# A change to a kernel

A Trainium2 kernel in raw Bass. Each change is traced through the code before it is run; then its result is given, and at the end why.

## The inputs

From the reference program:

~~~python
kernel_name = 'mk_early_fusion_d1_tok_img768_r4_d3c0bb'
~~~

The reference program's inputs, by name, type and shape:

~~~text
x: float32 [16, 3, 224, 224]
txt: float32 [16, 128, 192]
L0_tok_W: float32 [192, 768]
L0_tok_b: float32 [192]
L0_tok_class_token: float32 [192]
L0_tok_pos_emb: float32 [197, 192]
L0_attn_sc_token: float32 [1, 196, 192]
L0_attn_W_qkv: float32 [192, 576]
L0_attn_W_proj: float32 [192, 192]
L0_attn_b_proj: float32 [192]
L0_ffn_gate_w: float32 [8, 192]
L0_ffn_w1: float32 [8, 192, 768]
L0_ffn_b1: float32 [8, 768]
L0_ffn_w2: float32 [8, 768, 192]
L0_ffn_b2: float32 [8, 192]
~~~

## The kernel

This version passes the check below. Parts that the changes do not touch are left out, as marked.

~~~python
import concourse.bass as bass
from concourse import mybir
from contextlib import ExitStack
import numpy as np
F32 = mybir.dt.float32
F32R = mybir.dt.float32r
I32 = mybir.dt.int32
U32 = mybir.dt.uint32
ALU = mybir.AluOpType
ACT = mybir.ActivationFunctionType
AX = mybir.AxisListType
B, CH, IMG, P = 16, 3, 224, 16
G = IMG // P
D, H, DH = 192, 12, 16
TXT = 128
SC = 196
NPATCH = G * G
N = NPATCH + 1 + TXT
NP = N + 1
ROWS = [NPATCH // 2, NPATCH // 2 + 1, TXT]
FIRST = [0, ROWS[0], ROWS[0] + ROWS[1]]
NT = 3
SCR = SC // 2
KD = D // 2
HG = 4
NG = H // HG
KC5 = NT + 2
PX = 8
E, HID, TOPK = 8, 768, 2
T = B * N
BLK = 256
NBLK = (T * TOPK + E * (BLK - 1)) // BLK
REG = T + BLK
XROWS = E * REG + BLK
ROW = D + 1
SCALE = float(DH) ** -0.5
LN_EPS = 1e-5
SKIP = 1 << 20
KMAX, KEXP = 126, 128
QK_SLOTS = (10, 11, 12, 14)
UNITS = [23, 25, 26, 27, 29, 30, 31, 32, 33, 35, 37, 38, 39, 41, 43, 44, 45, 47]
def has(b):
    return not isinstance(b, int) or 0 <= b < B
def wait(eng, sem, value):
    if isinstance(value, int) and value <= 0:
        return
    eng.wait_ge(sem, value)
def hold(eng):
    eng.nop(nofuse=True)
def unit_at(i, s):
    for b, slot in ((i + 1, s + 30), (i + 2, s)):
        if slot in UNITS and has(b):
            return b, UNITS.index(slot)
    return None
def wait_nearest(eng, candidates):
    for b, sem, value in candidates:
        if has(b):
            wait(eng, sem, value)
            return
def run_steps(eng, step):
    for i in (-2, -1, 0):
        step(i, i % 2)
    with eng.Fori(1, B - 4, 2) as i:
        step(i, 1)
        step(i + 1, 0)
    for i in range(B - 3, B + 1):
        step(i, i % 2)
def build(nc, x, txt, tok_w, tok_b, cls, pos, sc_tok, w_qkv, w_proj, b_proj, gate_w, w1, b1, w2, b2, out, stop=None):
    eq_d = nc.dram_tensor("eq_d", [2, 2, 2, H, DH, NP], F32, kind="Internal").ap()
    em_d = nc.dram_tensor("em_d", [2, 2, H, NP], F32, kind="Internal").ap()
    ec_d = nc.dram_tensor("ec_d", [2, H, DH, SC], F32, kind="Internal").ap()
    xs_d = nc.dram_tensor("xs_d", [XROWS, ROW], F32, kind="Internal").ap()
    ys_d = nc.dram_tensor("ys_d", [TOPK * T, D], F32, kind="Internal").ap()
    keep = ExitStack()
    sb = lambda st, name, shape, dt=F32: st.enter_context(nc.sbuf_tensor(name, shape, dt))
    pb = lambda st, name, shape: st.enter_context(nc.psum_tensor(name, shape, F32))
    sem = lambda st, name: st.enter_context(nc.semaphore(name))
# ... lines 78 to 81 left out
        base = sb(keep, "base", [128, NT + 1, E])
# ... lines 83 to 89 left out
            ut = sb(attend, "ut", [128, 128])
            ones = sb(attend, "ones", [128, 128])
# ... lines 92 to 112 left out
def dump(nc, sem, hs, out):
    with ExitStack() as st:
        done = sem(st, "dbg_done")
        block = st.enter_context(nc.Block())
        @block.sync
        def _(sp):
            store_rows(sp, out, hs, done)
            sp.wait_ge(done, 16 * 4 * B)
def store_rows(sp, out, hs, done):
    for b in range(B):
        sp.dma_start(out[b, 1:1 + ROWS[0], :], hs[0:ROWS[0], b, 0, :]).then_inc(done, 16)
        sp.dma_start(out[b, 1 + ROWS[0]:1 + NPATCH, :], hs[0:ROWS[0], b, 1, :]).then_inc(done, 16)
        sp.dma_start(out[b, 0:1, :], hs[ROWS[0]:ROWS[1], b, 1, :]).then_inc(done, 16)
        sp.dma_start(out[b, NPATCH + 1:N, :], hs[0:TXT, b, 2, :]).then_inc(done, 16)
def setup(nc, sb, pb, sem, t):
    hs, ident, base = t["hs"], t["ident"], t["base"]
    wp, posb, wqkv, wpj, gt, ut, ones = (t[k] for k in "wp posb wqkv wpj gt ut ones".split())
    iota8, halfneg, ids, qs, ko, kc, va, vc, xt = (t[k] for k in "iota8 halfneg ids qs ko kc va vc xt".split())
    x, ec_d = t["x"], t["ec_d"]
    with ExitStack() as st:
# ... lines 133 to 146 left out
        JOBS = PX + 1 + 2 + 2 + 2
# ... lines 148 to 181 left out
        def _(pool):
            pool.memset(ident[:, :], 0.0).then_inc(zeroed, 1)
            pool.memset(ut[:, :], 0.0).then_inc(zeroed, 1)
            pool.wait_ge(zeroed, 2)
            pool.affine_select(out=ident[:, :], in_=ident[:, :], compare_op=ALU.not_equal, fill=1.0, base=0,
# ... lines 187 to 189 left out
            pool.iota(iota8[:, :], pattern=[[1, E]], base=0, channel_multiplier=0,
                      allow_small_or_imprecise_dtypes=True).then_inc(made, 1)
            pool.iota(base[:, 0, :], pattern=[[REG, E]], base=0, channel_multiplier=0,
                      allow_small_or_imprecise_dtypes=True).then_inc(made, 1)
            for tile in range(NT):
                pool.iota(ids[:, tile, :], pattern=[[T, TOPK]], base=FIRST[tile], channel_multiplier=1,
                          allow_small_or_imprecise_dtypes=True).then_inc(made, 1)
            pool.memset(halfneg[:, :], -0.5).then_inc(made, 1)
            for p in range(2):
# ... lines 199 to 279 left out
        def _(dve):
# ... lines 281 to 290 left out
            for c in range(2):
                dve.wait_ge(hi_done, c + 1)
                dve.tensor_tensor(kcs[:, 1, c, :], ps[(PX + 3 + c) % 4][0:KD, 0:SC], kcs[:, 0, c, :].bitcast(F32),
                                  ALU.subtract).then_inc(summed, 1)
            dve.wait_ge(summed, 4)
def attention(nc, sb, pb, sem, t):
    hs, gw, ident, base = t["hs"], t["gw"], t["ident"], t["base"]
    wp, posb, wqkv, wpj, gt, ut, ones = (t[k] for k in "wp posb wqkv wpj gt ut ones".split())
    iota8, halfneg, ids, qs, ko, kc, va, vc, xt, img = (t[k] for k in "iota8 halfneg ids qs ko kc va vc xt img".split())
    x, eq_d, em_d, xs_d = t["x"], t["eq_d"], t["em_d"], t["xs_d"]
    with ExitStack() as st:
# ... lines 302 to 308 left out
        mxp = sb(st, "mxp", [128, NT * H, 2])
        negm = sb(st, "negm", [128, NT, H])
        negm2 = sb(st, "negm2", [128, NT, 2, H])
# ... lines 312 to 319 left out
        rs2 = sb(st, "rs2", [128, NT])
        top = sb(st, "top", [128, NT, E])
        topi = sb(st, "topi", [128, NT, E], U32)
        topf = sb(st, "topf", [128, NT, TOPK])
        msk = sb(st, "msk", [128, NT, TOPK, E])
        both = sb(st, "both", [128, NT, E])
        ex = sb(st, "ex", [128, NT, E])
        zsum = sb(st, "zsum", [128, NT])
        den = sb(st, "den", [128, NT])
        place = sb(st, "place", [128, NT, E])
        pick = sb(st, "pick", [128, NT, TOPK, E])
        slotf = sb(st, "slotf", [128, NT, TOPK])
        slot = sb(st, "slot", [128, NT, TOPK], I32)
        ps_s = [pb(st, f"ps_s{i}", [128, 512]) for i in range(3)]
        ps_m = [pb(st, f"ps_m{i}", [128, 512]) for i in range(3)]
        ps_o = pb(st, "ps_o", [128, 512])
        ps_j = pb(st, "ps_j", [128, 512])
        S = {}
        for n in """img_in patch_done patch_used ln1_stat ln1_mv ln1_eps ln1_rstd xh_done xt_done xt_copied
                    qk_done qk_hi qk_split eq_out q_in k_in v_done v_copied
                    mx_filled mx_read mx_comb m_split mt_done mt_copied em_out m_in
                    st_filled exp_done pv_done ot_copied ot_turned rec_done on_done on_turned o2_copied
                    proj_done h2_done ln2_stat ln2_mv ln2_eps ln2_rstd xa_done xa_copied ids_next x2t_done x2t_copied
                    logit_done top_done topi_done topf_done msk_done both_done prefix_done base_step place_done
                    pick_done slotf_done slot_done ex_sub ex_done z_done den_a den_done rden_done gw_done
                    sent cleared""".split():
# ... lines 346 to 349 left out
        def _(sp):
            def load_image(b):
                for h in range(2):
                    for c in range(CH):
                        src = x[b, c].rearrange("(g y) w -> y g w", y=P)
                        r = h * CH * P + c * P
                        sp.dma_start(img[r:r + P, :, 0:IMG - PX * h], src[:, :, PX * h:IMG]).then_inc(S["img_in"], 16)
            def expand(b, par, g):
                hh = slice(HG * g, HG * g + HG)
                for qk, dst, order in ((0, qs[par], (0, 0, 1)), (1, ko[par], (0, 1, 0))):
                    for s, hl in enumerate(order):
                        sp.dma_start(dst[DH * s:DH * s + DH, hh, :].bitcast(F32),
                                     eq_d[par, qk, hl, hh].rearrange("h d n -> d h n")).then_inc(g_in[qk][g], 16)
            def step(i, par):
# ... lines 364 to 386 left out
                if has(i + 1):
                    wait(sp, S["mt_copied"], i + 2)
                    hold(sp)
                    sp.dma_start(em_d[1 - par].rearrange("l h n -> (l h) n"), mr[:, :].bitcast(F32)).then_inc(S["em_out"], 16)
# ... lines 391 to 405 left out
            def rstd(b, mv, rs, mv_done, eps_done, rstd_done):
                wait(pool, mv_done, 3 * b + 3)
                hold(pool)
                pool.tensor_scalar(rs[:, :], mv[:, :, 1], LN_EPS, None, ALU.add).then_inc(eps_done, 1)
                wait(pool, eps_done, b + 1)
                hold(pool)
                pool.tensor_tensor(rs[:, :], rs[:, :], halfneg[:, :], ALU.pow).then_inc(rstd_done, 1)
# ... lines 413 to 436 left out
        def _(act):
            def step(i, par):
                for s in range(30):
# ... lines 440 to 449 left out
                    if s in (3, 13, 23):
                        b, g = (i - 1, 2) if s == 3 else (i, s // 10 - 1)
                        if has(b):
                            wait(act, S["pv_done"], 15 * b + 5 * g + 5)
                            wait(act, S["ot_turned"], 3 * b + g)
                            act.activation(ots[:, :], ps_o[:, 0:N], ACT.Copy).then_inc(S["ot_copied"], 1)
                    if s in (8, 9) and has(i + 2):
                        c = s - 8
                        wait(act, S["xt_done"], 2 * (i + 2) + c + 1)
                        act.activation(xt[par][:, c, 0:N], ps_j[0:KD, 0:N], ACT.Copy).then_inc(S["xt_copied"], 1)
                    if s in (6, 7) and has(i - 1):
                        c = s - 6
                        wait(act, S["on_turned"], 2 * (i - 1) + c + 1)
                        wait(act, S["proj_done"], 2 * (i - 1))
                        act.activation(o2t[0:KD, c, :], ps_j[0:KD, 0:N], ACT.Copy).then_inc(S["o2_copied"], 1)
                    if s == 19 and has(i + 1):
                        b = i + 1
                        wait(act, S["mt_done"], b + 1)
                        wait(act, S["em_out"], 16 * b)
                        act.activation(mr[:, 0:N], ps_j[0:2 * H, 0:N], ACT.Copy).then_inc(S["mt_copied"], 1)
                    if s in (20, 21) and has(i - 1):
                        c = s - 20
                        wait(act, S["x2t_done"], 2 * (i - 1) + c + 1)
                        wait(act, S["logit_done"], i - 1)
                        act.activation(x2t[:, c, :], ps_j[0:KD, 0:N], ACT.Copy).then_inc(S["x2t_copied"], 1)
                    if s in QK_SLOTS and has(i + 2):
                        j = QK_SLOTS.index(s)
                        wait(act, S["qk_done"], 4 * (i + 2) + j + 1)
                        wait(act, S["eq_out"], 64 * (i + 2))
                        act.activation(qp[:, j // 2, 0, j % 2, :], ps_j[0:KD, 0:NP], ACT.Copy).then_inc(S["qk_hi"], 1)
                    if s == 24 and has(i - 1):
                        wait(act, S["ex_sub"], i)
# ... lines 482 to 493 left out
        def _(pe):
            def patches(i, tile, lo, hi_):
                for p in range(lo, hi_):
                    last = pe.matmul(ps_j[0:ROWS[0], tile * D:(tile + 1) * D],
                                     img[:, 7 * tile:7 * tile + 7, :].rearrange("k g (w q) -> k q (g w)", q=P)[:, p],
                                     wp[:, p, :], start=p == 0, stop=p == PX - 1)
                return last
            def turn(i, src, c, done):
                for tile in range(NT):
                    r = ROWS[tile]
                    last = pe.transpose(ps_j[0:KD, FIRST[tile]:FIRST[tile] + r], src(tile, r, c), ident[0:r, 0:r])
                last.then_inc(done, 1)
            def turn_outputs(b, g):
                pe.wait_ge(S["ot_copied"], 3 * b + g + 1)
                for tile in range(NT):
                    last = pe.transpose(ps_j[:, 128 * tile:128 * tile + 128], ots[:, FIRST[tile]:FIRST[tile] + 128],
                                        ident[:, :])
                last.then_inc(S["ot_turned"], 1)
            def values(i, tiles, par):
                for tile in tiles:
                    r = ROWS[tile]
                    for kd in range(2):
                        last = pe.matmul(ps_j[0:r, (tile % 2) * D:(tile % 2 + 1) * D],
                                         xt[1 - par][:, kd, FIRST[tile]:FIRST[tile] + r], wqkv[:, kd, 2 * D:3 * D],
                                         start=kd == 0, stop=kd == 1)
                last.then_inc(S["v_done"], 1)
# ... lines 520 to 533 left out
            def maxima(b, par, unit, fills):
# ... lines 535 to 539 left out
                for f in fills:
                    n = 3 * unit + f
                    bank = ps_m[n % 3]
                    wait(pe, S["mx_read"], 54 * b + n - 2)
                    for e in ((f,) if f < 2 else (0, 1)):
                        h = HG * g + 2 * pr + e
# ... lines 546 to 551 left out
            def step(i, par):
                for s in range(30):
# ... lines 554 to 568 left out
                    if unit:
                        maxima(unit[0], par if s in UNITS else 1 - par, unit[1], (0, 1))
                    if s < 4 and has(i + 2):
                        if s == 0:
# ... lines 573 to 576 left out
                        if s == 3:
                            last.then_inc(S["patch_done"], 1)
                    if s == 5 and has(i - 1):
                        wait_nearest(pe, [(i + 2, S["patch_used"], i + 3), (i, S["v_copied"], 3 * i + 3),
                                          (i - 1, S["on_done"], 3 * i - 1)])
                        turn_outputs(i - 1, 2)
                    if s in (6, 7) and has(i - 1):
                        c = s - 6
                        if c == 0:
                            pe.wait_ge(S["on_done"], 3 * i)
                        else:
                            pe.wait_ge(S["o2_copied"], 2 * (i - 1) + 1)
                        turn(i, lambda tile, r, c: on[0:r, tile, c * KD:(c + 1) * KD], c, S["on_turned"])
                    if s in (16, 17) and has(i - 1):
# ... lines 591 to 595 left out
                        for tile in (0, 1) if s == 16 else (2,):
                            rr = ROWS[tile]
                            for kd in range(2):
                                last = pe.matmul(ps_j[0:rr, (tile % 2) * D:(tile % 2 + 1) * D],
                                                 o2t[0:KD + kd, kd, FIRST[tile]:FIRST[tile] + rr],
                                                 wpj[0:KD + kd, kd, :], start=kd == 0, stop=kd == 1)
                        last.then_inc(S["proj_done"], 1)
                    if s in (8, 9) and has(i + 2):
                        c = s - 8
                        if c == 0:
                            pe.wait_ge(S["xh_done"], 3 * (i + 2) + 3)
                            wait_nearest(pe, [(i - 1, S["o2_copied"], 2 * i), (i + 2, S["patch_used"], i + 3)])
                        else:
                            pe.wait_ge(S["xt_copied"], 2 * (i + 2) + 1)
                        turn(i, lambda tile, r, c: xh[0:r, tile, c * KD:(c + 1) * KD], c, S["xt_done"])
                    if s in (20, 21) and has(i - 1):
                        c = s - 20
                        if c == 0:
                            pe.wait_ge(S["xa_done"], 3 * i)
                            wait_nearest(pe, [(i + 1, S["mt_copied"], i + 2), (i - 1, S["h2_done"], 3 * i)])
                        else:
                            pe.wait_ge(S["x2t_copied"], 2 * (i - 1) + 1)
                        turn(i, lambda tile, r, c: xa[0:r, tile, 0, c * KD:(c + 1) * KD], c, S["x2t_done"])
                    if s == 15 and has(i):
                        wait_nearest(pe, [(i + 2, S["qk_split"], 4 * (i + 3)), (i - 1, S["o2_copied"], 2 * i)])
                        turn_outputs(i, 0)
                    if s == 22 and has(i - 1):
                        pe.wait_ge(S["x2t_copied"], 2 * (i - 1) + 2)
                        for tile in range(NT):
                            rr = ROWS[tile]
                            for kd in range(2):
                                last = pe.matmul(ps_j[0:rr, tile * E:(tile + 1) * E],
                                                 x2t[:, kd, FIRST[tile]:FIRST[tile] + rr], gt[:, kd, :],
                                                 start=kd == 0, stop=kd == 1)
                        last.then_inc(S["logit_done"], 1)
                    if s in QK_SLOTS and has(i + 2):
                        j = QK_SLOTS.index(s)
                        if j == 0:
                            pe.wait_ge(S["xt_copied"], 2 * (i + 2) + 2)
                        else:
                            pe.wait_ge(S["qk_split"], 4 * (i + 2) + j)
                        for kd in range(2):
                            last = pe.matmul(ps_j[0:KD, 0:NP],
                                             wqkv[:, kd, (j // 2) * D + (j % 2) * KD:(j // 2) * D + (j % 2 + 1) * KD],
                                             xt[par][:, kd, :], start=kd == 0, stop=kd == 1)
                        last.then_inc(S["qk_done"], 1)
                    if s == 24 and has(i - 1):
                        pe.wait_ge(S["both_done"], i)
                        m = both[:, :, :].rearrange("p t e -> p (t e)")
                        pe.matmul(ps_j[:, 0:NT * E], ut[:, :], m, start=True, stop=True)
                        pe.matmul(ps_j[:, NT * E:2 * NT * E], ones[:, :], m, start=True, stop=True)\
                            .then_inc(S["prefix_done"], 1)
                    if s == 19 and has(i + 1):
                        pe.wait_ge(S["m_split"], 2 * (i + 2))
                        wait_nearest(pe, [(i - 1, S["h2_done"], 3 * i), (i, S["on_done"], 3 * i + 1),
                                          (i + 2, S["qk_split"], 4 * (i + 3))])
                        for tile in range(NT):
                            rr = ROWS[tile]
                            last = pe.transpose(ps_j[0:2 * H, FIRST[tile]:FIRST[tile] + rr],
                                                negm2[0:rr, tile, :, :].rearrange("p l h -> p (l h)"), ident[0:rr, 0:rr])
                        last.then_inc(S["mt_done"], 1)
                    if s == 25 and has(i):
                        wait_nearest(pe, [(i - 1, S["place_done"], i), (i + 1, S["mt_copied"], i + 2),
                                          (i, S["on_done"], 3 * i + 1)])
                        turn_outputs(i, 1)
                    if s in (26, 27) and has(i + 1):
                        if s == 26:
                            wait_nearest(pe, [(i, S["on_done"], 3 * i + 2), (i + 1, S["mt_copied"], i + 2)])
                        else:
                            pe.wait_ge(S["v_copied"], 3 * (i + 1) + 2)
# ... lines 666 to 672 left out
                    if unit:
                        maxima(unit[0], par if s in UNITS else 1 - par, unit[1], (2,))
            run_steps(pe, step)
        @block.vector
        def _(dve):
            def stats(b, src, stt, mv, s_stat, s_mv):
                hold(dve)
                for tile in range(NT):
                    r = ROWS[tile]
                    dve.bn_stats(stt[0:r, tile, :], src[0:r, b, tile, :]).then_inc(s_stat, 1)
                for tile in range(NT):
                    r = ROWS[tile]
                    wait(dve, s_stat, 3 * b + tile + 1)
                    hold(dve)
                    dve.bn_aggr(mv[0:r, tile, :], stt[0:r, tile, :]).then_inc(s_mv, 1)
            def maxima(b, unit, fills):
                g, tile, pr = unit // 6, unit % 6 // 2, unit % 2
                r = ROWS[tile]
                if unit == 0 and 0 in fills:
                    wait(dve, S["mx_comb"], b)
                for f in fills:
                    n = 3 * unit + f
                    c = tile * H + HG * g + 2 * pr
                    wait(dve, S["mx_filled"], 54 * b + n + 1)
                    if f < 2:
                        dve.tensor_reduce(mxp[0:r, c + f:c + f + 1, 0], ps_m[n % 3][0:r, 0:N], AX.X, ALU.max)\
                            .then_inc(S["mx_read"], 1)
                    else:
                        dve.tensor_reduce(mxp[0:r, c:c + 2, 1],
                                          ps_m[n % 3][0:r, 0:2 * SC].rearrange("p (e n) -> p e n", e=2),
                                          AX.X, ALU.max).then_inc(S["mx_read"], 1)
            def norm_outputs(b, g):
                o = ps_j[:, 0:NT * 128].rearrange("p (t h c) -> p t h c", t=NT, h=HG)
                wait(dve, S["ot_turned"], 3 * b + g + 1)
                dve.reciprocal(rec[:, :, :], o[:, :, :, DH]).then_inc(S["rec_done"], 1)
                wait(dve, S["rec_done"], 3 * b + g + 1)
                if g == 0:
                    wait(dve, S["on_turned"], 2 * b)
                w = HG * DH
                dve.tensor_tensor(on[:, :, g * w:(g + 1) * w].rearrange("p t (h c) -> p t h c", h=HG), o[:, :, :, 0:DH],
                                  rec[:, :, :].unsqueeze(3).broadcast_to([128, NT, HG, DH]), ALU.mult)\
                    .then_inc(S["on_done"], 1)
            def step(i, par):
                for s in range(30):
# ... lines 717 to 719 left out
                    if s == 4 and has(i + 2):
                        b = i + 2
                        wait(dve, S["patch_done"], b + 1)
                        dve.tensor_tensor(hs[0:ROWS[0], b, 0:2, :],
                                          ps_j[0:ROWS[0], 0:2 * D].rearrange("p (a d) -> p a d", a=2),
                                          posb[0:ROWS[0], :, :], ALU.add).then_inc(S["patch_used"], 1)
                        wait(dve, S["patch_used"], b + 1)
                        wait(dve, S["ln1_rstd"], b)
                        stats(b, hs, st1, mv1, S["ln1_stat"], S["ln1_mv"])
                    if s == 5 and has(i - 1):
                        norm_outputs(i - 1, 2)
                    if s in (16, 17) and has(i - 1):
                        b = i - 1
                        wait(dve, S["proj_done"], 2 * b + s - 15)
                        for tile in (0, 1) if s == 16 else (2,):
                            r = ROWS[tile]
                            dve.tensor_tensor(hs[0:r, b, tile, :], ps_j[0:r, (tile % 2) * D:(tile % 2 + 1) * D],
                                              hs[0:r, b, tile, :], ALU.add).then_inc(S["h2_done"], 1)
                        if s == 17:
# ... lines 739 to 741 left out
                    if s == 6 and has(i + 2):
# ... lines 743 to 745 left out
                        for tile in range(NT):
                            r = ROWS[tile]
                            dve.tensor_scalar(xh[0:r, tile, :], hs[0:r, b, tile, :], mv1[0:r, tile, 0:1],
                                              rs1[0:r, tile:tile + 1], ALU.subtract, ALU.mult).then_inc(S["xh_done"], 1)
                    if s == 19 and has(i - 1):
                        b = i - 1
# ... lines 752 to 754 left out
                        for tile in range(NT):
                            r = ROWS[tile]
                            dve.tensor_scalar(xa[0:r, tile, 0, 0:D], hs[0:r, b, tile, :], mv2[0:r, tile, 0:1],
                                              rs2[0:r, tile:tile + 1], ALU.subtract, ALU.mult).then_inc(S["xa_done"], 1)
                    if s == 15 and has(i):
                        norm_outputs(i, 0)
                    if s == 22 and has(i - 1):
                        b = i - 1
                        wait(dve, S["logit_done"], b + 1)
                        hold(dve)
                        for tile in range(NT):
                            r = ROWS[tile]
                            dve.max(top[0:r, tile, :], ps_j[0:r, tile * E:(tile + 1) * E]).then_inc(S["top_done"], 1)
                        for tile in range(NT):
                            r = ROWS[tile]
                            wait(dve, S["top_done"], 3 * b + tile + 1)
                            hold(dve)
                            dve.max_index(topi[0:r, tile, :], top[0:r, tile, :], ps_j[0:r, tile * E:(tile + 1) * E])\
                                .then_inc(S["topi_done"], 1)
                        wait(dve, S["topi_done"], 3 * b + 3)
                        dve.tensor_copy(topf[:, :, :], topi[:, :, 0:TOPK]).then_inc(S["topf_done"], 1)
                        wait(dve, S["topf_done"], b + 1)
                        full = [128, NT, TOPK, E]
                        dve.tensor_tensor(msk[:, :, :, :], iota8[:, :].unsqueeze(1).unsqueeze(1).broadcast_to(full),
# ... lines 779 to 781 left out
                        dve.tensor_tensor(both[:, :, :], msk[:, :, 0, :], msk[:, :, 1, :], ALU.add)\
                            .then_inc(S["both_done"], 1)
                        dve.tensor_tensor(ex[:, :, :], top[:, :, :], top[:, :, 0:1].broadcast_to([128, NT, E]),
                                          ALU.subtract).then_inc(S["ex_sub"], 1)
                    if s in QK_SLOTS and has(i + 2):
                        j = QK_SLOTS.index(s)
                        wait(dve, S["qk_hi"], 4 * (i + 2) + j + 1)
                        dve.tensor_tensor(qp[:, j // 2, 1, j % 2, :], ps_j[0:KD, 0:NP],
                                          qp[:, j // 2, 0, j % 2, :].bitcast(F32), ALU.subtract)\
                            .then_inc(S["qk_split"], 1)
                    if s == 24 and has(i - 1):
                        b = i - 1
                        wait(dve, S["prefix_done"], b + 1)
                        for tile in range(NT):
                            wait(dve, S["base_step"], 4 * b + tile)
                            dve.tensor_tensor(base[:, tile + 1, :], ps_j[:, (NT + tile) * E:(NT + tile + 1) * E],
                                              base[:, tile, :], ALU.add).then_inc(S["base_step"], 1)
                        wait(dve, S["base_step"], 4 * b + NT)
                        dve.tensor_tensor(place[:, :, :], ps_j[:, 0:NT * E].rearrange("p (t e) -> p t e", t=NT),
                                          base[:, 0:NT, :], ALU.add).then_inc(S["place_done"], 1)
                        wait(dve, S["place_done"], b + 1)
                        dve.tensor_copy(base[:, 0, :], base[:, NT, :]).then_inc(S["base_step"], 1)
                        dve.tensor_tensor(pick[:, :, :, :], msk[:, :, :, :],
                                          place[:, :, :].unsqueeze(2).broadcast_to([128, NT, TOPK, E]), ALU.mult)\
                            .then_inc(S["pick_done"], 1)
                        wait(dve, S["pick_done"], b + 1)
                        dve.tensor_reduce(slotf[:, :, :], pick[:, :, :, :], AX.X, ALU.add).then_inc(S["slotf_done"], 1)
                        wait(dve, S["slotf_done"], b + 1)
                        wait(dve, S["sent"], 96 * b)
                        dve.tensor_copy(slot[:, :, :], slotf[:, :, :]).then_inc(S["slot_done"], 1)
                    if s == 18 and has(i + 1):
                        b = i + 1
                        wait(dve, S["mx_read"], 54 * b + 54)
                        wait(dve, S["mt_done"], b)
                        dve.tensor_reduce(negm[:, :, :].rearrange("p t h -> p (t h)"), mxp[:, :, :], AX.X, ALU.max,
                                          negate=True).then_inc(S["mx_comb"], 1)
                        wait(dve, S["mx_comb"], b + 1)
                        dve.tensor_copy(negm2[:, :, 0, :].bitcast(F32R), negm[:, :, :]).then_inc(S["m_split"], 1)
                        wait(dve, S["m_split"], 2 * b + 1)
                        dve.tensor_tensor(negm2[:, :, 1, :].bitcast(F32R), negm[:, :, :], negm2[:, :, 0, :],
                                          ALU.subtract).then_inc(S["m_split"], 1)
                    if s == 28 and has(i - 1):
                        b = i - 1
                        wait(dve, S["ex_done"], b + 1)
                        dve.tensor_reduce(zsum[:, :], ex[:, :, :], AX.X, ALU.add).then_inc(S["z_done"], 1)
                        wait(dve, S["z_done"], b + 1)
                        dve.scalar_tensor_tensor(out=den[:, :], in0=zsum[:, :], scalar=1e-9, in1=ex[:, :, 1],
# ... lines 829 to 839 left out
                    if unit:
                        maxima(unit[0], unit[1], (2,))
            dve.memset(mxp[:, :, :], 0.0).then_inc(S["cleared"], 1)
            dve.memset(topi[:, :, :], 99).then_inc(S["cleared"], 1)
            dve.memset(top[:, :, :], 0.0).then_inc(S["cleared"], 1)
            dve.memset(mv1[:, :, :], 1.0).then_inc(S["cleared"], 1)
            dve.memset(mv2[:, :, :], 1.0).then_inc(S["cleared"], 1)
            dve.memset(mr[:, N:NP].bitcast(F32), 0.0).then_inc(S["cleared"], 1)
            dve.memset(ones[:, :], 1.0).then_inc(S["cleared"], 1)
            dve.memset(o2t[KD:KD + 1, :, :], 1.0).then_inc(S["cleared"], 1)
            dve.wait_ge(S["cleared"], 8)
            run_steps(dve, step)
            dve.wait_ge(S["gw_done"], B)
def routing(nc, sb, pb, sem, t):
    base, xs_d, table = t["base"], t["xs_d"], t["table"]
    with ExitStack() as st:
# ... lines 856 to 870 left out
        def _(pool):
            pool.memset(zrow[:, :, 0:D], 0.0).then_inc(made, 1)
            pool.iota(zrow[:, :, D:ROW].bitcast(I32), pattern=[[0, 2], [0, 1]], base=SKIP,
                      channel_multiplier=0).then_inc(made, 1)
            pool.iota(start[:, :], pattern=[[REG, E]], base=0, channel_multiplier=0,
                      allow_small_or_imprecise_dtypes=True).then_inc(made, 1)
            pool.iota(iblk[:, :], pattern=[[1, NBLK]], base=0, channel_multiplier=0,
                      allow_small_or_imprecise_dtypes=True).then_inc(made, 1)
        @block.vector
        def _(dve):
            dve.wait_ge(made, 4)
            dve.tensor_copy(nexti[:, :], base[0:1, 0, :]).then_inc(ready, 1)
            dve.tensor_tensor(count[:, :], base[0:1, 0, :], start[:, :], ALU.subtract).then_inc(chain, 1)
            dve.wait_ge(chain, 1)
            dve.tensor_scalar(counti[:, :], count[:, :], float(BLK - 1), None, ALU.add).then_inc(chain, 1)
# ... lines 886 to 901 left out
            dve.tensor_tensor(part[:, :, :], past[:, :, :], skip[:, :].unsqueeze(1).broadcast_to(full), ALU.mult)\
                .then_inc(chain, 1)
            dve.tensor_reduce(tabf[:, 0, :], past[:, :, :], AX.X, ALU.add).then_inc(chain, 1)
            dve.wait_ge(chain, 7 + E)
            dve.tensor_reduce(tabf[:, 1, :], part[:, :, :], AX.X, ALU.add).then_inc(chain, 1)
            dve.wait_ge(chain, 9 + E)
            dve.tensor_scalar(tabf[:, 0, :], tabf[:, 0, :], float(E - 1), None, ALU.min).then_inc(chain, 1)
# ... lines 909 to 916 left out
        def _(sp):
            sp.wait_ge(made, 2)
            sp.dma_start(xs_d[E * REG:XROWS, :].rearrange("(a p) n -> p a n", p=128), zrow[:, :, :]).then_inc(filled, 16)
            sp.wait_ge(ready, 1)
            for e in range(E):
                row = sp.value_load(nexti[0:1, e:e + 1], min_val=e * REG, max_val=e * REG + T)
                sp.dma_start(xs_d[bass.ds(row, BLK), :].rearrange("(a p) n -> p a n", p=128), zrow[:, :, :])\
                    .then_inc(filled, 16)
            sp.wait_ge(filled, 16 * (E + 1))
def experts(nc, sb, pb, sem, t):
    ident, xs_d, ys_d, table = t["ident"], t["xs_d"], t["ys_d"], t["table"]
    HC = HID // 128
    RING = 4
# ... lines 930 to 947 left out
        def after(blk, d=1):
            i, p, uses = blk
            return i + d, (p + d) % RING, uses + (p + d) // RING
        def run_blocks(eng, one):
            for i in range(RING):
                one((i, i, 0))
            turns = NBLK // RING
            with eng.Fori(1, turns - 1) as n:
                for p in range(RING):
                    one((n * RING + p, p, n))
            for i in range(RING * (turns - 1), NBLK):
                one((i, i % RING, i // RING))
# ... lines 960 to 980 left out
            def turn(blk):
                i, p, uses = blk
                wait(pe, x_in[p], 16 * (uses + 1))
                wait(pe, xt_copied, i)
                for c in range(2):
                    for a in range(2):
                        last = pe.transpose(ps_t[0:KD, c * BLK + a * 128:c * BLK + a * 128 + 128],
                                            xb[p][:, a, c * KD:(c + 1) * KD], ident[:, :])
                last.then_inc(xt_done, 1)
# ... lines 990 to 1002 left out
            def down(blk):
                i, p, uses = blk
                wait(pe, w2_in[p], 32 * (uses + 1))
                wait(pe, h_act, 3 * i + 3)
                wait(pe, y_sum, i)
                for a in range(2):
                    for m in range(HC):
                        last = pe.matmul(ps_y[:, a * D:(a + 1) * D], ht[p][:, m, a * 128:(a + 1) * 128],
                                         w2b[p][:, m, :], start=m == 0, stop=m == HC - 1)
                last.then_inc(y_done, 1)
            def one(blk):
                if isinstance(blk[0], int) and blk[0] == 0:
                    turn(blk)
                    up(blk)
                    turn(after(blk))
                    return
                up(blk)
                if not isinstance(blk[0], int) or blk[0] + 1 < NBLK:
                    turn(after(blk))
                down(after(blk, -1))
# ... lines 1023 to 1025 left out
        def _(act):
            def one(blk):
                i, p, uses = blk
                wait(act, y_done, i - RING + 1)
                for m in range(HC // 2):
                    wait(act, h_done, 3 * i + m + 1)
                    act.activation(ht[p][:, 2 * m:2 * m + 2, :], ps_h[p % 2][m][:, :].rearrange("p (m n) -> p m n", m=2),
                                   ACT.Gelu).then_inc(h_act, 1)
            run_blocks(act, one)
        @block.vector
        def _(dve):
            def copy(blk):
                i, p, uses = blk
                wait(dve, xt_done, i + 1)
                wait(dve, h_done, 3 * (i - RING + 1))
                dve.tensor_copy(xbt[p][0:KD, :, :], ps_t[0:KD, :].rearrange("p (c n) -> p c n", c=2)).then_inc(xt_copied, 1)
            def finish(blk):
                i, p, uses = blk
                wait(dve, y_done, i + 1)
                wait(dve, w2_in[p], 32 * (uses + 1))
                wait(dve, y_sent[p], 32 * uses)
                dve.tensor_tensor(yb[p][:, :, :], ps_y[:, 0:2 * D].rearrange("p (a d) -> p a d", a=2),
                                  b2b[p][:, :].unsqueeze(1).broadcast_to([128, 2, D]), ALU.add).then_inc(y_sum, 1)
            def one(blk):
                if isinstance(blk[0], int) and blk[0] == 0:
                    copy(blk)
                    copy(after(blk))
                    return
                if not isinstance(blk[0], int) or blk[0] + 1 < NBLK:
                    copy(after(blk))
                finish(after(blk, -1))
# ... lines 1057 to 1061 left out
        def _(pool):
            def one(blk):
                i, p, uses = blk
                wait(pool, y_sum, i + 1)
                hold(pool)
                for a in range(2):
                    pool.indirect_dma_start(
                        ys_d, bass.IndirectOffsetOnAxis(ap=xb[p][:, a, D:ROW].bitcast(I32), axis=0), yb[p][:, a, :], None,
                        bounds_check=TOPK * T - 1, oob_is_err=False).then_inc(y_sent[p], 16)
            run_blocks(pool, one)
            for p in range(RING):
                pool.wait_ge(y_sent[p], 32 * NBLK // RING)
def combine(nc, sb, pb, sem, t):
    hs, gw, ys_d, out = t["hs"], t["gw"], t["ys_d"], t["out"]
    BUF = 4
# ... lines 1077 to 1082 left out
        def _(sp):
            def load(b, p):
                wait(sp, summed, NT * (b - BUF + 1))
                for tile in range(NT):
                    r = ROWS[tile]
                    rows = ys_d.rearrange("(k n) d -> n k d", k=TOPK)
                    at = b * N + FIRST[tile]
                    sp.dma_start(yl[p][0:r, tile, :, :], rows[bass.ds(at, r)] if not isinstance(b, int) else rows[at:at + r])\
                        .then_inc(y_in[p], 16)
            for b in range(B):
                load(b, b % BUF)
        @block.vector
        def _(dve):
            for b in range(B):
                p = b % BUF
                dve.wait_ge(y_in[p], 48 * (b // BUF + 1))
                for k in range(TOPK):
                    for tile in range(NT):
                        r = ROWS[tile]
                        if k:
                            dve.wait_ge(half, NT * b + tile + 1)
                        dve.scalar_tensor_tensor(out=hs[0:r, b, tile, :], in0=yl[p][0:r, tile, k, :],
                                                 scalar=gw[0:r, b, tile, k:k + 1], in1=hs[0:r, b, tile, :],
                                                 op0=ALU.mult, op1=ALU.add).then_inc(summed if k else half, 1)
        @block.scalar
        def _(act):
            for b in range(B):
                act.wait_ge(summed, NT * b + 2)
                act.dma_start(out[b, 1:1 + ROWS[0], :], hs[0:ROWS[0], b, 0, :]).then_inc(stored, 16)
                act.dma_start(out[b, 1 + ROWS[0]:1 + NPATCH, :], hs[0:ROWS[0], b, 1, :]).then_inc(stored, 16)
                act.dma_start(out[b, 0:1, :], hs[ROWS[0]:ROWS[1], b, 1, :]).then_inc(stored, 16)
                act.wait_ge(summed, NT * b + 3)
                act.dma_start(out[b, NPATCH + 1:N, :], hs[0:TXT, b, 2, :]).then_inc(stored, 16)
            act.wait_ge(stored, 16 * 4 * B)
_INS = ['x', 'txt', 'L0_tok_W', 'L0_tok_b', 'L0_tok_class_token', 'L0_tok_pos_emb', 'L0_attn_sc_token', 'L0_attn_W_qkv',
        'L0_attn_W_proj', 'L0_attn_b_proj', 'L0_ffn_gate_w', 'L0_ffn_w1', 'L0_ffn_b1', 'L0_ffn_w2', 'L0_ffn_b2']
def kernel(**inputs):
# ... lines 1120 to 1125 left out
    for name in _INS:
        a = _np.ascontiguousarray(inputs[name])
        arrays[f"in_{name}_dram"] = a
        args.append(nc.dram_tensor(f"in_{name}_dram", a.shape, _mybir.dt.from_np(a.dtype), kind="ExternalInput").ap())
    res = nc.dram_tensor("out_0_dram", (B, N, D), _mybir.dt.float32, kind="ExternalOutput").ap()
# ... lines 1131 to 1134 left out
~~~

## The check

Each version is built for the chip and then run in the instruction-level simulator with its race detector on. The run must end, and the outputs must be finite and agree with the reference within bounds. A version can fail by a data race, a semaphore race, a deadlock, NaN or inf, wrong values, a read of memory that it has not written, or a refusal by the build. The simulator fills memory that was never written with NaN and refuses most reads of bytes that still belong to an earlier tile.

## Change 1, to the kernel above

~~~diff
--- before.py
+++ after.py
@@ -37,8 +37,8 @@
 LN_EPS = 1e-5
 SKIP = 1 << 20
 KMAX, KEXP = 126, 128
-QK_SLOTS = (10, 11, 12, 14)
-UNITS = [23, 25, 26, 27, 29, 30, 31, 32, 33, 35, 37, 38, 39, 41, 43, 44, 45, 47]
+QK_SLOTS = (11, 12, 13, 14)
+UNITS = [23, 25, 26, 27, 29, 30, 31, 32, 33, 35, 37, 38, 39, 41, 42, 43, 44, 46]
 def has(b):
     return not isinstance(b, int) or 0 <= b < B
 def wait(eng, sem, value):
@@ -334,6 +334,7 @@
         ps_m = [pb(st, f"ps_m{i}", [128, 512]) for i in range(3)]
         ps_o = pb(st, "ps_o", [128, 512])
         ps_j = pb(st, "ps_j", [128, 512])
+        ps_lg = ps_j[:, NT * 128:]
         S = {}
         for n in """img_in patch_done patch_used ln1_stat ln1_mv ln1_eps ln1_rstd xh_done xt_done xt_copied
                     qk_done qk_hi qk_split eq_out q_in k_in v_done v_copied
@@ -453,12 +454,12 @@
                             wait(act, S["pv_done"], 15 * b + 5 * g + 5)
                             wait(act, S["ot_turned"], 3 * b + g)
                             act.activation(ots[:, :], ps_o[:, 0:N], ACT.Copy).then_inc(S["ot_copied"], 1)
-                    if s in (8, 9) and has(i + 2):
-                        c = s - 8
+                    if s in (9, 10) and has(i + 2):
+                        c = s - 9
                         wait(act, S["xt_done"], 2 * (i + 2) + c + 1)
                         act.activation(xt[par][:, c, 0:N], ps_j[0:KD, 0:N], ACT.Copy).then_inc(S["xt_copied"], 1)
-                    if s in (6, 7) and has(i - 1):
-                        c = s - 6
+                    if s in (7, 8) and has(i - 1):
+                        c = s - 7
                         wait(act, S["on_turned"], 2 * (i - 1) + c + 1)
                         wait(act, S["proj_done"], 2 * (i - 1))
                         act.activation(o2t[0:KD, c, :], ps_j[0:KD, 0:N], ACT.Copy).then_inc(S["o2_copied"], 1)
@@ -580,8 +581,8 @@
                         wait_nearest(pe, [(i + 2, S["patch_used"], i + 3), (i, S["v_copied"], 3 * i + 3),
                                           (i - 1, S["on_done"], 3 * i - 1)])
                         turn_outputs(i - 1, 2)
-                    if s in (6, 7) and has(i - 1):
-                        c = s - 6
+                    if s in (7, 8) and has(i - 1):
+                        c = s - 7
                         if c == 0:
                             pe.wait_ge(S["on_done"], 3 * i)
                         else:
@@ -600,8 +601,8 @@
                                                  o2t[0:KD + kd, kd, FIRST[tile]:FIRST[tile] + rr],
                                                  wpj[0:KD + kd, kd, :], start=kd == 0, stop=kd == 1)
                         last.then_inc(S["proj_done"], 1)
-                    if s in (8, 9) and has(i + 2):
-                        c = s - 8
+                    if s in (9, 10) and has(i + 2):
+                        c = s - 9
                         if c == 0:
                             pe.wait_ge(S["xh_done"], 3 * (i + 2) + 3)
                             wait_nearest(pe, [(i - 1, S["o2_copied"], 2 * i), (i + 2, S["patch_used"], i + 3)])
@@ -624,7 +625,7 @@
                         for tile in range(NT):
                             rr = ROWS[tile]
                             for kd in range(2):
-                                last = pe.matmul(ps_j[0:rr, tile * E:(tile + 1) * E],
+                                last = pe.matmul(ps_lg[0:rr, tile * E:(tile + 1) * E],
                                                  x2t[:, kd, FIRST[tile]:FIRST[tile] + rr], gt[:, kd, :],
                                                  start=kd == 0, stop=kd == 1)
                         last.then_inc(S["logit_done"], 1)
@@ -642,8 +643,8 @@
                     if s == 24 and has(i - 1):
                         pe.wait_ge(S["both_done"], i)
                         m = both[:, :, :].rearrange("p t e -> p (t e)")
-                        pe.matmul(ps_j[:, 0:NT * E], ut[:, :], m, start=True, stop=True)
-                        pe.matmul(ps_j[:, NT * E:2 * NT * E], ones[:, :], m, start=True, stop=True)\
+                        pe.matmul(ps_lg[:, 0:NT * E], ut[:, :], m, start=True, stop=True)
+                        pe.matmul(ps_lg[:, NT * E:2 * NT * E], ones[:, :], m, start=True, stop=True)\
                             .then_inc(S["prefix_done"], 1)
                     if s == 19 and has(i + 1):
                         pe.wait_ge(S["m_split"], 2 * (i + 2))
@@ -655,7 +656,7 @@
                                                 negm2[0:rr, tile, :, :].rearrange("p l h -> p (l h)"), ident[0:rr, 0:rr])
                         last.then_inc(S["mt_done"], 1)
                     if s == 25 and has(i):
-                        wait_nearest(pe, [(i - 1, S["place_done"], i), (i + 1, S["mt_copied"], i + 2),
+                        wait_nearest(pe, [(i - 1, S["x2t_copied"], 2 * i), (i + 1, S["mt_copied"], i + 2),
                                           (i, S["on_done"], 3 * i + 1)])
                         turn_outputs(i, 1)
                     if s in (26, 27) and has(i + 1):
@@ -728,6 +729,17 @@
                         stats(b, hs, st1, mv1, S["ln1_stat"], S["ln1_mv"])
                     if s == 5 and has(i - 1):
                         norm_outputs(i - 1, 2)
+                    if s == 17 and has(i + 1):
+                        b = i + 1
+                        wait(dve, S["mx_read"], 54 * b + 54)
+                        wait(dve, S["mt_done"], b)
+                        dve.tensor_reduce(negm[:, :, :].rearrange("p t h -> p (t h)"), mxp[:, :, :], AX.X, ALU.max,
+                                          negate=True).then_inc(S["mx_comb"], 1)
+                        wait(dve, S["mx_comb"], b + 1)
+                        dve.tensor_copy(negm2[:, :, 0, :].bitcast(F32R), negm[:, :, :]).then_inc(S["m_split"], 1)
+                        wait(dve, S["m_split"], 2 * b + 1)
+                        dve.tensor_tensor(negm2[:, :, 1, :].bitcast(F32R), negm[:, :, :], negm2[:, :, 0, :],
+                                          ALU.subtract).then_inc(S["m_split"], 1)
                     if s in (16, 17) and has(i - 1):
                         b = i - 1
                         wait(dve, S["proj_done"], 2 * b + s - 15)
@@ -764,12 +776,12 @@
                         hold(dve)
                         for tile in range(NT):
                             r = ROWS[tile]
-                            dve.max(top[0:r, tile, :], ps_j[0:r, tile * E:(tile + 1) * E]).then_inc(S["top_done"], 1)
+                            dve.max(top[0:r, tile, :], ps_lg[0:r, tile * E:(tile + 1) * E]).then_inc(S["top_done"], 1)
                         for tile in range(NT):
                             r = ROWS[tile]
                             wait(dve, S["top_done"], 3 * b + tile + 1)
                             hold(dve)
-                            dve.max_index(topi[0:r, tile, :], top[0:r, tile, :], ps_j[0:r, tile * E:(tile + 1) * E])\
+                            dve.max_index(topi[0:r, tile, :], top[0:r, tile, :], ps_lg[0:r, tile * E:(tile + 1) * E])\
                                 .then_inc(S["topi_done"], 1)
                         wait(dve, S["topi_done"], 3 * b + 3)
                         dve.tensor_copy(topf[:, :, :], topi[:, :, 0:TOPK]).then_inc(S["topf_done"], 1)
@@ -794,10 +806,10 @@
                         wait(dve, S["prefix_done"], b + 1)
                         for tile in range(NT):
                             wait(dve, S["base_step"], 4 * b + tile)
-                            dve.tensor_tensor(base[:, tile + 1, :], ps_j[:, (NT + tile) * E:(NT + tile + 1) * E],
+                            dve.tensor_tensor(base[:, tile + 1, :], ps_lg[:, (NT + tile) * E:(NT + tile + 1) * E],
                                               base[:, tile, :], ALU.add).then_inc(S["base_step"], 1)
                         wait(dve, S["base_step"], 4 * b + NT)
-                        dve.tensor_tensor(place[:, :, :], ps_j[:, 0:NT * E].rearrange("p (t e) -> p t e", t=NT),
+                        dve.tensor_tensor(place[:, :, :], ps_lg[:, 0:NT * E].rearrange("p (t e) -> p t e", t=NT),
                                           base[:, 0:NT, :], ALU.add).then_inc(S["place_done"], 1)
                         wait(dve, S["place_done"], b + 1)
                         dve.tensor_copy(base[:, 0, :], base[:, NT, :]).then_inc(S["base_step"], 1)
@@ -809,17 +821,6 @@
                         wait(dve, S["slotf_done"], b + 1)
                         wait(dve, S["sent"], 96 * b)
                         dve.tensor_copy(slot[:, :, :], slotf[:, :, :]).then_inc(S["slot_done"], 1)
-                    if s == 18 and has(i + 1):
-                        b = i + 1
-                        wait(dve, S["mx_read"], 54 * b + 54)
-                        wait(dve, S["mt_done"], b)
-                        dve.tensor_reduce(negm[:, :, :].rearrange("p t h -> p (t h)"), mxp[:, :, :], AX.X, ALU.max,
-                                          negate=True).then_inc(S["mx_comb"], 1)
-                        wait(dve, S["mx_comb"], b + 1)
-                        dve.tensor_copy(negm2[:, :, 0, :].bitcast(F32R), negm[:, :, :]).then_inc(S["m_split"], 1)
-                        wait(dve, S["m_split"], 2 * b + 1)
-                        dve.tensor_tensor(negm2[:, :, 1, :].bitcast(F32R), negm[:, :, :], negm2[:, :, 0, :],
-                                          ALU.subtract).then_inc(S["m_split"], 1)
                     if s == 28 and has(i - 1):
                         b = i - 1
                         wait(dve, S["ex_done"], b + 1)
~~~

### Trace

1. The diff, in order.
 - `QK_SLOTS` becomes (11, 12, 13, 14). `UNITS` ends 41, 42, 43, 44, 46 instead of 41, 43, 44, 45, 47.
 - New name `ps_lg = ps_j[:, NT * 128:]`: columns 384 to 511 of `ps_j`.
 - ACT and PE move the `xh` turn to slots 9, 10 (`xt_done`, `xt_copied`) and the `on` turn to 7, 8 (`on_turned`, `o2_copied`).
 - The logit matmuls (s 22) and prefix matmuls (s 24) write `ps_lg`.
 - PE at s 25 waits `x2t_copied` 2*i in place of `place_done` i.
 - DVE runs the maxima combination (`negm`, `negm2`, `mx_comb`, `m_split`) at s 17, not s 18.
 - DVE `max`, `max_index`, the `base` steps and `place` read `ps_lg`.

2. `UNITS` holds 23, 25, 26, 27, 29, 30, 31, 32, 33, 35, 37, 38, 39, 41, 42, 43, 44, 46: 18 entries, so 54 fills per batch, as `54 * b + 54` needs. No s in 23..29 has s+30 in the list, so `unit_at` never has two claims. The last unit, 46, runs at s 16 for b = i+1. DVE issues its fills (0,1) early and fill 2 at the end of s 16, before s 17. The combination at s 17 then waits `mx_read` 54b+54, which comes from earlier instructions on its own queue. No cycle here.

3. Combination at s 17: does `negm2` get overwritten before the previous transpose has read it? `wait(dve, S["mt_done"], b)` covers the transposes of batch b-1, issued at s 19 one step earlier. The two inner waits, `mx_comb` b+1 and `m_split` 2b+1, travelled with the block. PE at s 19 still waits `m_split` 2*(i+2), equal to 2b+2 for b = i+1. For the next batch, unit 0 at s 23 waits `mx_comb` before writing `mxp`. Closed.

4. Moved `on` turn, i = 1: PE s 7 waits `on_done` 3, supplied by DVE's `norm_outputs(0, 2)` at s 5. ACT s 7 waits `on_turned` 1 and copies. PE s 8 waits `o2_copied` 1. PE s 9 waits `xh_done` 12 for batch 3, from DVE s 6, and `o2_copied` 2 from ACT s 8. PE s 10 waits `xt_copied` 7, and s 11 waits `xt_copied` 8. Each wait is met by an earlier slot on another queue. At the end, `has(i+2)` is false and only the `on` chain remains; s 15 then falls back to `o2_copied` 2*i.

5. New `QK_SLOTS` chain, i = 0, batch 2: PE s 11 produces `qk_done` 9, ACT copies `qk_hi` 9, DVE subtracts `qk_split` 9, and PE s 12 waits `qk_split` 9. Slot 12 now also carries unit 42: its fills wait only on `mx_read` of fills three back, from the preceding unit.
 ACT at s 13 first copies `ots`, waiting `pv_done` 5 for g = 0, then does qk j = 2. PE at s 14 depends on that. Could `pv_done` be produced only after PE's s 14 matmul? The slot of the PV matmuls is left out, so no deadlock can be shown from the printed lines.

6. `ps_lg` shape: 512 - 384 = 128 columns. Logits use 0:24 of it and prefixes 0:48, thus 384:432 of `ps_j`. Other printed users stay below, among them `turn` to 325, `turn_outputs` to 384, patches and values to 384, qk to 326. All bytes read by `max`, `max_index`, `base` and `place` are written under the same name first. Slicing is within bounds, and matmul to PSUM with VectorE reads is legal. The view is still one bank: `ps_j` is [128, 512] fp32, 2 KiB per partition.

7. Accumulation bits: prefix matmuls with `start=True` clear bits across the bank. Each group on `ps_j` finishes its kd pair before PE issues another group, so no open group loses bits. Closed.

8. s 22 to s 24: PE writes logits after `x2t_copied` 2*(i-1)+2, so ACT has left the bank. The prefix matmuls wait `both_done` i; DVE reaches that through `topi_done`, `topf_done` and the mask, after its logit reads. Closed for both bytes and bank.

9. s 24 to s 25 is the removed wait. PE issues the prefix matmuls, the second with `.then_inc(S["prefix_done"], 1)`. DVE then reads `ps_lg` in three `base` steps and one `place`, ending with `place_done`. At s 25 PE calls `turn_outputs(i, 1)`, transposing into `ps_j[:, 128 * tile:128 * tile + 128]`, columns 0 to 383, all 128 partitions. Bytes are disjoint, but bank and all four quadrants are the same. What orders PE's writes after DVE's reads?
 - `x2t_copied` 2*i: PE already waited for that value at s 22. It orders nothing new.
 - `ot_copied` 3*i+2: from ACT's s 23 copy, which depends on `pv_done` and `ot_turned` 3i+1. The printed ACT s 23 lines need nothing from DVE's s 24.
 - PE's unit at 25 is unit 1, n = 3 and 4, waiting `mx_read` 54b+1 and 54b+2. Those come from unit 0, which DVE reads at s 23, fills 0 and 1 early in that slot, before s 24.
 - PE's in-order queue orders only its own prefix matmul and transpose.
 So for i = 1 DVE can be reading `ps_j[:, 408:416]` for `base` while PE transposes into columns 0:128.

10. Is disjointness of columns enough? The Trainium skill on PSUM says two engines in the same bank and quadrant at once collide even on disjoint columns: the hardware does not stall, a `PSUM_COLLISION` error is raised, and colliding reads mostly return wrong data. All 128 partitions are involved, so quadrants do not separate them. The pair recurs for i = 1 to B-1, where both `has(i-1)` and `has(i)` hold. At i = 0 there is no prefix, and at i = B no `turn_outputs` at s 25.

11. After s 25, `norm_outputs(i, 1)` is queued on DVE behind the s 24 work, and PE's s 26 waits `on_done` 3*i+2. Later users of the bank therefore come after the place reads. Only the s 25 transposes are exposed.

12. Weighing: the counts, moved turns and moved combination close on printed lines. The one open fault is the PE write beside VectorE reads of the `ps_j` bank once `place_done` no longer stands between them. PE may go ahead as soon as the s 23 copy is in, while DVE still has a chain of four dependent instructions to run. The forecast is an unordered PSUM bank conflict. The remaining doubts are whether the detector counts disjoint columns and whether an unseen wait orders the pair.

Verdict before the run: it fails with a data race (chance of passing: 24 in 100).

### Result

The version failed with a data race.

~~~text
PsumBankConflict: PSUM bank conflict (core 0): PE WRITE(ps_j) and the earlier DVE READ(ps_j) both use PSUM bank 7, partitions 0-31, and nothing orders them: the earlier instruction is DVE instruction #277 and engine PE is only synchronized with DVE instructions through #275.
Prior Instruction I-6362 : DVE TensorTensor wait:S[base_step]>=R[DVE_tmp_6359] out=[dt.float32@base_set+8:[[32, 128], [1, 8]]] in=[dt.float32@ps_j_set+408:[[512, 128], [1, 8]], dt.float32@base_set:[[32, 128], [1, 8]]] op=AluOpType.add  update:S[base_step]++1
Current Instruction I-3720 :  PE Matmult wait:S[ot_copied]>=R[PE_tmp_3717] out=[dt.float32@ps_j_set:[[512, 128], [1, 128]]] in=[dt.float32@ident_set:[[128, 128], [1, 128]], dt.float32@ots_set:[[325, 128], [1, 128]]] start_tensor_calc=True stop_tensor_calc=True is_transpose=True tile_size=(128, 128) tile_position=(0, 0) 
~~~

## Trying a fix

Steps 9 and 10 found this. PE I-3720 is the slot-25 transpose; DVE #277, I-6362, reads `ps_j` at 408, the first `base` step. PE is synchronized through #275 only. Restoring `place_done` i covers all four reads; moving columns cannot, because bank 7 is shared.

~~~diff
--- before.py
+++ after.py
@@ -657,5 +657,5 @@
                         last.then_inc(S["mt_done"], 1)
                     if s == 25 and has(i):
-                        wait_nearest(pe, [(i - 1, S["x2t_copied"], 2 * i), (i + 1, S["mt_copied"], i + 2),
+                        wait_nearest(pe, [(i - 1, S["place_done"], i), (i + 1, S["mt_copied"], i + 2),
                                           (i, S["on_done"], 3 * i + 1)])
                         turn_outputs(i, 1)
~~~

`place_done` reaches i when batch i-1 has finished its last slot-24 read of `ps_lg`, and the three `base` steps complete before it. DVE needs only the slot-24 `prefix_done` from PE, so the wait closes no cycle. The `ps_lg` view, the moved turns and the earlier combination stay. The run had already passed slot 13 of step 0; the remaining risk is a later conflict or a left-out wait tied to a moved slot. A pass is likely. Chance of passing: 90 in 100.

The patched version passed the check.

The run confirms that with `place_done` i restored no conflict is reported and no deadlock follows, in the simulator only, as the patched version was not run on a chip. The patch cures the fault. It gives up the overlap of the slot-25 transposes with the `base` and `place` reads. `ps_lg`, the moved turns and the earlier combination stay, but none was tested alone.

## Why change 1 failed

The deciding rule is that different engines must be ordered per PSUM bank and quadrant, not per address; the message applies it, and the Trainium skill on PSUM states it. Before the change the `place_done` wait kept PE out until the last read of the prefix sums.

A chip could be harmed: by the skill page, an overlap in time raises `PSUM_COLLISION` and colliding reads mostly return wrong data. Whether the two overlap there was not run.

The trace in hindsight. The forecast was right, with the reported cause. Step 9 decided it by testing the remaining waits; step 10 supplied the bank rule.

Two steps are false in part, neither bearing on the fault. Step 4's "met by an earlier slot" does not hold for ACT at s 7: its `on_turned` 1 comes from PE in the same slot, which makes no cycle. Step 7 says "Each group on `ps_j` finishes its kd pair". The patch groups have no kd pair: `start=p == 0, stop=p == PX - 1` makes eight matmuls in each, issued over slots 0 and 1 for tile 0 and slots 2 and 3 for tile 1. Their order is partly left out, and the change does not touch them.

The result settles both closing doubts: the detector counts disjoint columns of one bank, and no unseen wait orders the pair. Step 5 left the `pv_done` order open on left-out lines; the patched version keeps those slots and ends in the simulator. The early fills of steps 2 and 9, step 5's "wait only on `mx_read`" and step 11's place of `norm_outputs(i, 1)` also rest on left-out lines.

To carry over. When a change moves data to other columns of the same PSUM bank and drops the wait that kept another engine out, check the order by bank and quadrant; disjoint columns do not replace the wait.
